# A change to a kernel

A Trainium2 kernel in raw Bass. Each change is traced through the code before it is run; then its result is given, and at the end why.

## The inputs

From the reference program:

~~~python
kernel_name = 'mk_conv_attn_hybrid_d2_conv_nchw512_r4_4c7895'
~~~

The reference program's inputs, by name, type and shape:

~~~text
x: float32 [4, 128, 16, 16]
L0_conv_wq: float32 [16, 128]
L0_conv_bq: float32 [16]
L0_conv_wk: float32 [16, 128]
L0_conv_bk: float32 [16]
L0_conv_wv: float32 [128, 128]
L0_conv_bv: float32 [128]
L0_conv_gamma: float32 [1]
L1_attn_Wk: float32 [128, 128]
L1_attn_Wq: float32 [128, 128]
L1_attn_Wv: float32 [128, 128]
L1_ffn_gate_w: float32 [8, 128]
L1_ffn_w1: float32 [8, 512, 128]
L1_ffn_b1: float32 [8, 512]
L1_ffn_w2: float32 [8, 128, 512]
L1_ffn_b2: float32 [8, 128]
~~~

## The kernel

This version passes the check below. Parts that the changes do not touch are left out, as marked.

~~~python
import numpy as np
import concourse.bass as bass
from concourse import mybir
from concourse.alu_op_type import AluOpType as ALU
from contextlib import ExitStack
B, C, H, W = 4, 128, 16, 16
TOK = H * W
T = B * TOK
HALF = T // 2
NHALF = T // HALF
C8 = C // 8
QK = 2 * C8
HEADS, DK = 8, 16
E, HID = 8, 512
MT = HID // 128
K2N = 2
K8 = W // K2N
WQ, W4 = 4, 4
TILES = HALF // 128
EPS = 1e-5
GR, HR = 4, 4
# ... lines 22 to 28 stand in the diff
    comb_rows_dram = nc.dram_tensor("comb_rows", (NHALF, E, HALF), f32, kind="Internal").ap()
    with ExitStack() as ctx:
        def sb(name, shape, dt=f32):
            return ctx.enter_context(nc.sbuf_tensor(name, shape, dt))
        def sem(name):
            return ctx.enter_context(nc.semaphore(name))
        cst = sb("cst", [128, CONSTS])
        ident, avg, cen = cst[:, ID0:ID0 + 128], cst[:, AVG0:AVG0 + 128], cst[:, CEN0:CEN0 + 128]
        ones_par = cst[:, ONE0:ONE0 + 64].rearrange("p (g c) -> p g c", g=2)
        row16 = cst[:, ROW0:ROW0 + 1]
        index = cst[:, INDEX0:INDEX0 + E]
        convw_sb = sb("convw_sb", [128, QK + C])
        convb_sb = sb("convb_sb", [96 + C8, 1])
        bv_sb = sb("bv_sb", [128, C])
        share = sb("share", [128, 128])
        gamma_sb = sb("gamma_sb", [128, 1])
        attw_sb = sb("attw_sb", [128, 5 * 128])
        gate_sb = sb("gate_sb", [128, E])
        b2_sb = sb("b2_sb", [128, E])
        b1_sb = sb("b1_sb", [128, E * MT])
        with ExitStack() as early:
            w1raw = [early.enter_context(nc.sbuf_tensor(f"w1raw{e}", [128, HID], f32)) for e in range(E)]
        w2h = [sb(f"w2h{e}", [128, HID], f32r) for e in range(E)]
        w1h = [sb(f"w1h{e}", [128, HID], f32r) for e in range(E)]
        w1l = [sb(f"w1l{e}", [128, HID], f32r) for e in range(E)]
        w2_sb = sb("w2_sb", [128, E, HID])
        x_sb = sb("x_sb", [128, T])
        t1 = sb("t1", [128, T])
# ... lines 57 to 62 stand in the diff
        combB = room[:, 0:4096].rearrange("p (e t) -> p e t", e=E)
        G = room[:, 4096:4096 + GR * HALF].rearrange("p (g t) -> p g t", g=GR)
        part = room[:, 6144:7168].rearrange("p (s t) -> p s t", s=2)
        A = room[:, 0:2048].rearrange("p (k w v) -> p w k v", k=K8, w=W)
        S = room[:, 2048:4096].rearrange("p (q w k v) -> p q w k v", q=WQ, w=W4, k=K8)
        vT = room[:, 4096:5120].rearrange("p (k c) -> p k c", c=C)
        cq = room[0:32 + C8, 5120:7168].rearrange("p (b w h k) -> p b w h k", b=B, w=W, h=H)
        ck = room[0:32 + C8, 7168:7680].rearrange("p (b n) -> p b n", b=B)
        nv, ny = (sb(n, [128, 2, TILES]) for n in ("nv", "ny"))
        half_power, euler = (sb(n, [128, TILES]) for n in ("half_power", "euler"))
        cmax = sb("cmax", [128, WQ, W4 * K8])
        csum = sb("csum", [128, WQ, W4, K8])
        crcp = sb("crcp", [128, WQ, W4, K8])
# ... lines 76 to 80 left out
        comb = sb("comb", [128, NHALF, TILES, E])
        combT = room[0:E, 7168:8192]
        x2h = sb("x2h", [128, T], f32r)
        x2l = sb("x2l", [128, T], f32r)
# ... lines 85 to 90 left out
        shared_probs = sb("shared_probs", [128, 2, 4, 2, TOK])
        pairs = sb("pairs", [128, 2, 4, TOK])
        with ExitStack() as early:
            first_probs = early.enter_context(nc.sbuf_tensor("first_probs", [128, 2, 4, 2, TOK], f32))
            first_nmx = early.enter_context(nc.sbuf_tensor("first_nmx", [128, 2, TILES, 128], f32))
            first_vpad = early.enter_context(nc.sbuf_tensor("first_vpad", [128, TILES, HEADS, 32], f32))
            first_kT = [early.enter_context(nc.sbuf_tensor(f"first_kT{g}", [128, HALF], f32)) for g in range(2)]
            first_qT = [early.enter_context(nc.sbuf_tensor(f"first_qT{g}", [128, HALF], f32)) for g in range(2)]
        Gh = sb("Gh", [128, GR, HALF], f32r)
        Gl = sb("Gl", [128, GR, HALF], f32r)
        w2l = [sb(f"w2l{e}", [128, HID], f32r) for e in range(E)]
        nmx, vpad = (first_nmx, other_nmx), (first_vpad, other_vpad)
# ... lines 103 to 108 stand in the diff
        w1_in, w2_in = [sem(f"w1_in{e}") for e in range(E)], [sem(f"w2_in{s}") for s in range(2)]
# ... lines 110 to 115 stand in the diff
        last_A_ready = sem("last_A_ready")
        conv_done, t1_ready = sem("conv_done"), sem("t1_ready")
        table_loaded = sem("table_loaded")
        centered, dev_ready, sq_ready = sem("centered"), sem("dev_ready"), sem("sq_ready")
        var_done, spread_done, rstd_ready, xn_ready = sem("var_done"), sem("spread_done"), sem("rstd_ready"), sem("xn_ready")
        spread_out, other_xn = sem("spread_out"), sem("other_xn")
        qkv_done, act_kq_ready, dve_kq_ready = sem("qkv_done"), sem("act_kq_ready"), sem("dve_kq_ready")
        v_done, v_ready, vzero = sem("v_done"), sem("v_ready"), sem("vzero")
        raw_done, max_ready = sem("raw_done"), sem("max_ready")
        nmT_done, nmT_ready = sem("nmT_done"), sem("nmT_ready")
        score_done, prob_ready, paired, pv_done = sem("score_done"), sem("prob_ready"), sem("paired"), sem("pv_done")
        sums_done = sem("sums_done")
        rcp_ready, att_ready, t2_ready = sem("rcp_ready"), sem("att_ready"), sem("t2_ready")
        logits_done, x2h_ready, x2l_ready = sem("logits_done"), sem("x2h_ready"), sem("x2l_ready")
        gstep, gap_ready, gexp_ready, comb_ready = sem("gstep"), sem("gap_ready"), sem("gexp_ready"), sem("comb_ready")
        onehot_ready, gsum_ready, grcp_ready = sem("onehot_ready"), sem("gsum_ready"), sem("grcp_ready")
        combT_done, combT_ready, comb_out = sem("combT_done"), sem("combT_ready"), sem("comb_out")
        combB_in = [sem(f"combB_in{e}") for e in range(E)]
        w2h_ready, w2l_ready = sem("w2h_ready"), sem("w2l_ready")
        g_high = {name: sem(f"g_high_{name}") for name in ("act", "dve")}
        g_low = sem("g_low")
        up_done, gelu_done, down_done = sem("up_done"), sem("gelu_done"), sem("down_done")
        part_ready, acc_done, out_sent = sem("part_ready"), sem("acc_done"), sem("out_sent")
        block = ctx.enter_context(nc.Block())
        def cols(p):
            return slice(p * HALF, (p + 1) * HALF)
# ... lines 142 to 147 left out
        VISITS = NHALF * E
        LAGS = [1] * 9 + [2, 3, 4, 2, 3, 4] + [5, 2, 3, 4] * 2 + [5, 2] + [3] * (MT * VISITS - 25)
        STEPS = MT * VISITS
        WEIGH_LAG = 9
        NORM_COLS = 2 * [slice(0, TOK), slice(TOK, HALF), slice(HALF, T)]
        CEN_BANK = [0, 1, 2, 2, 3, 4]
        VAR_BANK = [3, 5, 4, 6, 7, 5]
        OTHER_SPREAD_BANK = 2
        FIRST_KQ, SECOND_KQ = (6, 7, 5, 1), ((0, 0), (0, TOK), (1, 0), (1, TOK))
        KQ_BANK = (4, 5, 6, 7)
        V_BANK = [0, 2]
        WARM_BANK = [3, 4, 0, 1]
        U_BANK, Y_BANK, GATE_BANK = (0, 1), (2, 3), (3, 4)
        GATING = [0, 32]
        RAW0, RAW_STEPS, NORM = 2, 8, 27
        SCORES, ATTENDS = {11: 4, 15: 5, 19: 6, 23: 7}, {16: 2, 24: 3}
        LATE_SCORES = (19,)
        HEADS_AT = {0: (2, 3)}
# ... lines 166 to 172 stand in the diff
            return "dve" if n < ACT_HIGH else "act"
        def high_count(n):
            return sum(high_engine(k) == high_engine(n) for k in SPLIT if k <= n)
        def split_count(n):
            return sum(k <= n for k in SPLIT)
        def downs(n):
            return range(max(0, n - LAGS[n - 1]) if n else 0, n + 1 - LAGS[n])
        def part_of(tiles, g, rows, c):
            p = c.start // HALF
            return tiles[p][g][rows, c.start - p * HALF:c.stop - p * HALF]
        def probs_of(u):
            return (first_probs if u < 2 else shared_probs)[:, u % 2]
        def norm_tiles(n):
            cols = NORM_COLS[n]
            return range(cols.start // 128, cols.stop // 128)
        def paired_by(u, s):
            return 2 * sum(PAIRED[:u]) + s + 1
        def raw_slot(n):
            r = n - RAW0
            return (TILES + r // 2, r % 2) if 0 <= r < RAW_STEPS else None
        def weigh_visit(n):
            for k in range(VISITS):
                if n == MT * k + WEIGH_LAG - 2 * (k > E):
                    return k
            return None
        @block.sync
        def _(sp):
# ... lines 200 to 205 stand in the diff
                sp.dma_start(w1raw[e][:, :], w1[:, e * HID:(e + 1) * HID]).then_inc(w1_in[e], 16)
            sp.dma_start(gate_sb[:, :], gate).then_inc(cst_in, 16)
            sp.dma_start(b2_sb[:, :], b2).then_inc(cst_in, 16)
            sp.dma_start(b1_sb[:, :], b1).then_inc(cst_in, 16)
            def comb_everywhere(p, part):
                if part == 0:
                    sp.wait_ge(combT_ready, p + 1)
                    sp.dma_start(comb_rows_dram[p], combT[:, cols(p)]).then_inc(comb_out, 16)
                    sp.wait_ge(comb_out, 16 * (p + 1))
                for e in range(E)[part * E // 2:(part + 1) * E // 2]:
                    if p:
                        sp.wait_ge(part_ready, e + 1)
                    sp.dma_start(combB[:, e, :], comb_rows_dram[p, e, :].partition_broadcast(128))\
                        .then_inc(combB_in[e], 16)
            for e in range(2, E):
                sp.dma_start(w1raw[e][:, :], w1[:, e * HID:(e + 1) * HID]).then_inc(w1_in[e], 16)
            for n in range(2):
                half = slice(n * E // 2, (n + 1) * E // 2)
                sp.dma_start(w2_sb[:, half, :], w2[:, half, :]).then_inc(w2_in[n], 16)
            for p in range(NHALF):
                comb_everywhere(p, 0)
                comb_everywhere(p, 1)
            for p in range(NHALF):
                sp.wait_ge(acc_done, E * (p + 1))
                sp.dma_start(out[:, cols(p)], t2[:, cols(p)]).then_inc(out_sent, 16)
            sp.wait_ge(out_sent, 16 * NHALF)
        @block.gpsimd
        def _(pool):
            nc.gpsimd.memset(room[0:32 + C8, 5120:7680], 0.0).then_inc(czero, 1)
            nc.gpsimd.memset(half_power[:, :], -0.5)
            nc.gpsimd.memset(euler[:, :], float(np.exp(1.0))).then_inc(powers, 1)
            for p in range(NHALF):
                nc.gpsimd.memset(vpad[p][:, :, :, :], 0.0).then_inc(vzero, 1)
                nc.gpsimd.memset(nmx[p][:, :, :, :], 0.0).then_inc(vzero, 1)
            for q in range(WQ - 1):
                pool.wait_ge(crcp_ready, q + 1)
                a = A[:, q * W4:(q + 1) * W4, :, :]
                nc.gpsimd.tensor_tensor(a, a, crcp[:, q].unsqueeze(3).broadcast_to([128, W4, K8, W]), ALU.mult)\
# ... lines 244 to 255 left out
            def pair(u, s):
# ... lines 257 to 260 left out
                nc.gpsimd.tensor_tensor(pairs[:, u % 2, j, :], probs_of(u)[:, j, 0, :], probs_of(u)[:, j, 1, :],
                                        ALU.add).then_inc(paired, 1)
            def accumulate(k, s, p):
                pool.wait_ge(part_ready, k + 1)
                if not (isinstance(k, int) and k == 0):
                    pool.wait_ge(acc_done, k)
                nc.gpsimd.tensor_tensor(t2[:, cols(p)], t2[:, cols(p)], part[:, s, :], ALU.add).then_inc(acc_done, 1)
            def rstd(n):
                pool.wait_ge(nv_ready, n + 1)
                if n >= 2:
                    pool.wait_ge(spread_done, n - 1)
                k = len(norm_tiles(n))
                nc.gpsimd.tensor_tensor(ny[:, n % 2, 0:k], nv[:, n % 2, 0:k], half_power[:, 0:k], ALU.pow)\
                    .then_inc(rstd_ready, 1)
            def gate_exp(p):
                pool.wait_ge(gap_ready, p + 1)
                nc.gpsimd.tensor_tensor(g_exp[:, :], euler[:, :], g_gap[:, :], ALU.pow).then_inc(gexp_ready, 1)
# ... lines 278 to 286 stand in the diff
                low_weights(e)
            for u in range(3):
                for s in range(2):
                    pair(u, s)
            rstd(3)
            rstd(4)
            for n in range(STEPS):
                for p in range(NHALF):
                    if n == GATING[p] + G_EXP:
                        gate_exp(p)
                if n == NORM + 2:
                    rstd(5)
                if n in SCORES:
                    for s in range(2):
                        pair(SCORES[n], s)
# ... lines 302 to 305 left out
                        accumulate(k, k % 2, k // E)
            accumulate(VISITS - 2, 0, 1)
        @block.scalar
        def _(act):
            act.dma_start(convw_sb[:, :], convw).then_inc(convw_in, 16)
            act.dma_start(convb_sb[:, :], convb).then_inc(convb_in, 16)
            act.dma_start(gamma_sb[:, :], gamma.partition_broadcast(128)).then_inc(gamma_in, 16)
            act.wait_ge(tzero, 1)
            nc.scalar.activation(table[0:1, 0:1], table[0:1, 0:1], ACT.Exp).then_inc(table_loaded, 1)
            act.wait_ge(convb_in, 16)
            act.wait_ge(czero, 1)
            for p in range(NHALF):
# ... lines 318 to 324 stand in the diff
                act.wait_ge(shifted, q + 1)
                nc.scalar.activation(A[:, q * W4:(q + 1) * W4, :, :], S[:, q], ACT.Exp).then_inc(exp_ready, 1)
            def load_table(function):
                nc.scalar.activation(table[0:1, 0:1], cst[0:1, 0:1], function).then_inc(table_loaded, 1)
            def norm_square(n):
                c = NORM_COLS[n]
                act.wait_ge(centered, n + 1)
                nc.scalar.activation(sq[:, c], PS[:, CEN_BANK[n], 0:c.stop - c.start], ACT.Square).then_inc(sq_ready, 1)
            def norm_dev(n):
                c = NORM_COLS[n]
                nc.scalar.activation(dev[:, c], PS[:, CEN_BANK[n], 0:c.stop - c.start], ACT.Copy).then_inc(dev_ready, 1)
            def high_weights(e):
# ... lines 337 to 342 left out
            def high_gelu(n):
                act.wait_ge(gelu_done, n + 1)
                act.wait_ge(down_done, n - GR + 1)
                nc.scalar.activation(Gh[:, n % GR, :], G[:, n % GR, :], ACT.Copy)\
                    .then_inc(g_high["act"], 1)
            def heads_out(n, src, c):
                g = n // 2
                if n % 2 == 0:
                    nc.scalar.activation(part_of(kT, g, slice(None), c), src, ACT.Copy).then_inc(act_kq_ready, 1)
                else:
                    nc.scalar.activation(part_of(qT, g, slice(None), c), src, ACT.Identity, bias=row16).then_inc(act_kq_ready, 1)
            def first_heads(n):
# ... lines 355 to 361 stand in the diff
                act.wait_ge(qkv_done, 8 + n + 1)
                heads_out(n, PS[:, KQ_BANK[n], :], cols(1))
            def values_out(p):
                act.wait_ge(v_done, p + 1)
                act.wait_ge(vzero, 2 * (p + 1))
                dst = vpad[p][:, :, :, :].rearrange("p t h c -> p (t h c)")\
                    .rearrange("p (th r) -> p th r", r=64)
                src = PS[:, V_BANK[p], :].rearrange("p (th r) -> p th r", r=32)
                for par in range(2):
                    nc.scalar.activation(dst[:, :, 48 * par:48 * par + DK], src[:, :, DK * par:DK * (par + 1)], ACT.Copy)\
                        .then_inc(v_ready, 1)
            def exps(u, s):
# ... lines 374 to 381 left out
            def gelu(n):
# ... lines 383 to 385 left out
                if k in SPLIT:
                    act.wait_ge(g_low, split_count(k))
                elif k >= 0:
                    act.wait_ge(down_done, k + 1)
                nc.scalar.activation(G[:, n % GR, :], PS[:, U_BANK[n % 2], :], ACT.Gelu, bias=b1_sb[:, c:c + 1])\
                    .then_inc(gelu_done, 1)
            def conv_values_out(i):
                act.wait_ge(vT_done, i + 1)
                nc.scalar.activation(vT[:, 4 * i:4 * i + 4, :].rearrange("p a c -> p (a c)"), PS[:, 4 + i, :], ACT.Copy)\
                    .then_inc(vT_ready, 1)
            conv_exp(0)
            conv_exp(1)
# ... lines 398 to 405 stand in the diff
                norm_square(n)
            for n in range(2):
                norm_dev(n)
            norm_square(2)
            norm_dev(2)
# ... lines 411 to 420 stand in the diff
                for s in range(2):
                    exps(u, s)
            norm_square(3)
            norm_dev(3)
            norm_square(4)
            norm_dev(4)
            other_heads(0)
            load_table(ACT.Gelu)
            other_heads(1)
            for n in range(STEPS):
                if n in SCORES:
                    for s in range(2):
# ... lines 433 to 440 left out
                if n in HIGH_W2:
                    high_weights2(HIGH_W2[n])
                if n == NORM:
                    norm_square(5)
                    norm_dev(5)
        @block.vector
        def _(dve):
            nc.vector.memset(table[0:1, 0:1], 0.0).then_inc(tzero, 1)
            nc.vector.memset(spin.bitcast(f32), 0.0).then_inc(spin_ready, 1)
            nc.vector.memset(share[:, :], 1.0 / 128).then_inc(share_ready, 1)
            dve.wait_ge(convb_in, 16)
            dve.wait_ge(czero, 1)
# ... lines 453 to 462 stand in the diff
                nc.vector.tensor_reduce(cmax[:, q], e, AX.X, ALU.max).then_inc(cmax_ready, 1)
                dve.wait_ge(cmax_ready, q + 1)
                nc.vector.tensor_tensor(S[:, q].rearrange("p w k v -> p (w k) v"), e,
                                        cmax[:, q].unsqueeze(2).broadcast_to([128, W4 * K8, W]),
                                        ALU.subtract).then_inc(shifted, 1)
            def sums(q):
                dve.wait_ge(exp_ready, q + 1)
                nc.vector.tensor_reduce(csum[:, q], A[:, q * W4:(q + 1) * W4, :, :], AX.X, ALU.add)\
                    .then_inc(csum_ready, 1)
                dve.wait_ge(csum_ready, q + 1)
                nc.vector.reciprocal(crcp[:, q], csum[:, q]).then_inc(crcp_ready, 1)
            def scale(q):
                dve.wait_ge(crcp_ready, q + 1)
                a = A[:, q * W4:(q + 1) * W4, :, :]
                nc.vector.tensor_tensor(a, a, crcp[:, q].unsqueeze(3).broadcast_to([128, W4, K8, W]), ALU.mult)\
# ... lines 478 to 480 left out
            sums(0)
            shift(2)
            sums(1)
            shift(3)
            sums(2)
            sums(3)
# ... lines 487 to 489 left out
            def conv_add(n):
# ... lines 491 to 495 left out
                nc.vector.scalar_tensor_tensor(
                    t1[:, c].rearrange("p (b n) -> p b n", b=k), PS[:, 4 + b:4 + b + k, 0:TOK],
                    gamma_sb[:, 0:1], x_sb[:, c].rearrange("p (b n) -> p b n", b=k),
                    ALU.mult, ALU.add).then_inc(t1_ready, 1)
# ... lines 500 to 504 left out
            def norm_variance(n):
# ... lines 506 to 509 left out
                nc.vector.tensor_scalar(nv[:, n % 2, 0:k], PS[:, VAR_BANK[n], 0:k], EPS, None, ALU.add)\
                    .then_inc(nv_ready, 1)
            def norm_out(n):
                dve.wait_ge(dev_ready, n + 1)
                dve.wait_ge(spread_done, n + 1)
                c = NORM_COLS[n]
                nc.vector.tensor_tensor(xn[:, c], dev[:, c], PS[:, VAR_BANK[n], 0:c.stop - c.start],
                                        ALU.mult).then_inc(xn_ready, 1)
            def heads_out(n):
                g = n // 2
                dve.wait_ge(qkv_done, n + 1)
# ... lines 521 to 523 left out
                else:
                    nc.vector.tensor_scalar(part_of(qT, g, slice(None), c), src, row16, None, ALU.add).then_inc(dve_kq_ready, 1)
# ... lines 526 to 537 left out
            def image_max_rows(b):
                tok = slice(b * TOK, (b + 1) * TOK)
                for g in range(2):
                    bank, c = NMT_BANK[b][g]
                    dve.wait_ge(nmT_done, 2 * b + (2 if b == 0 else g + 1))
                    nc.vector.tensor_tensor(part_of(kT, g, slice(None), tok), part_of(kT, g, slice(None), tok), PS[:, bank, c:c + TOK], ALU.add)\
                        .then_inc(nmT_ready, 1)
            def max_rows():
                for g in range(2):
                    dve.wait_ge(nmT_done, 4 + g + 1)
                    nc.vector.tensor_tensor(part_of(kT, g, slice(None), cols(1)), part_of(kT, g, slice(None), cols(1)), PS[:, 4 + g, :], ALU.add)\
                        .then_inc(nmT_ready, 1)
            def attend(b):
# ... lines 551 to 558 left out
                nc.vector.tensor_tensor(t2[:, tok], t1[:, tok], att[:, b % 2, :], ALU.add).then_inc(t2_ready, 1)
# ... lines 560 to 584 left out
            def top_weights(p):
                dve.wait_ge(gexp_ready, p + 1)
                dve.wait_ge(onehot_ready, 2 * (p + 1))
                nc.vector.tensor_scalar(g_sum[:, :], g_exp[:, :], 1.0, None, ALU.add).then_inc(gsum_ready, 1)
# ... lines 589 to 591 left out
                then(nc.vector.tensor_tensor(g_oh1[:, :, :], g_oh1[:, :, :], g_oh2[:, :, :], ALU.add))
# ... lines 593 to 595 left out
            def comb_rows(p):
                dve.wait_ge(combT_done, p + 1)
                nc.vector.tensor_copy(combT[:, cols(p)], PS[0:E, GATE_BANK[p], :]).then_inc(combT_ready, 1)
            def high_gelu(n):
                dve.wait_ge(gelu_done, n + 1)
                if n == SPLIT0:
                    dve.wait_ge(pv_done, 4)
                    dve.wait_ge(sums_done, 4)
                if n >= SPLIT0 + GR:
# ... lines 605 to 610 left out
            def weigh(k):
# ... lines 612 to 615 left out
                nc.vector.scalar_tensor_tensor(part[:, k % 2, :], PS[:, Y_BANK[k % 2], :], b2_sb[:, k % E:k % E + 1],
                                               combB[:, k % E, :], ALU.add, ALU.mult).then_inc(part_ready, 1)
# ... lines 618 to 646 left out
            for n in range(STEPS):
# ... lines 648 to 662 left out
                for p in range(NHALF):
# ... lines 664 to 672 left out
                if n in SPLIT and n < ACT_HIGH:
                    high_gelu(n)
                if n in SPLIT:
                    low_gelu(n)
            weigh(VISITS - 1)
            dve.wait_ge(part_ready, VISITS)
            dve.wait_ge(acc_done, VISITS - 1)
            nc.vector.tensor_tensor(t2[:, cols(1)], t2[:, cols(1)], part[:, (VISITS - 1) % 2, :], ALU.add).then_inc(acc_done, 1)
        @block.tensor
        def _(pe):
            mm = nc.tensor.matmul
            def turn(count, bank=6):
                for _ in range(count):
                    mm(PS[:, bank, :], spin[:, 0:128], spin, start=True, stop=True)
            pe.wait_ge(spin_ready, 1)
            turn(5)
            pe.wait_ge(convw_in, 16)
# ... lines 690 to 706 stand in the diff
                        last = mm(PS[32 * b:32 * (b + 1), q, w * K8 * W:(w + 1) * K8 * W],
# ... lines 708 to 715 stand in the diff
                    if k % 4 == 1:
                        turn(1)
                last.then_inc(vT_done, 1)
            def conv_bias(i):
                if i == 0:
                    pe.wait_ge(share_ready, 1)
                    pe.wait_ge(bv_in, 16)
                mm(PS[:, 4 + i, :].rearrange("p (a c) -> p a c", c=C), share[:, :],
                   bv_sb[:, :].unsqueeze(1).broadcast_to([128, 4, C]), start=True, stop=False, skip_group_check=True)
            def conv_apply(g):
                if g == 0:
                    pe.wait_ge(vT_ready, 2)
# ... lines 728 to 730 left out
                for k in range(K8):
                    for b in range(B):
                        rows = slice(32 * b, 32 * (b + 1))
                        last = mm(PS[:, 4 + b, g * 128:(g + 1) * 128], vT[rows, k, :],
                                  A[rows, 8 * g:8 * (g + 1), k, :], start=(k == 0), stop=(k == K8 - 1))
                        if g and k == K8 - 1:
                            last.then_inc(conv_done, 1)
            def norm_center(n):
                c = NORM_COLS[n]
                if n < 3:
                    pe.wait_ge(t1_ready, n + 1)
                else:
                    pe.wait_ge(t2_ready, (1, 2, 4)[n - 3])
                mm(PS[:, CEN_BANK[n], 0:c.stop - c.start], cen, (t1 if n < 3 else t2)[:, c], start=True, stop=True)\
                    .then_inc(centered, 1)
            def norm_var(n):
                pe.wait_ge(sq_ready, n + 1)
                for j, t in enumerate(norm_tiles(n)):
                    last = mm(PS[:, VAR_BANK[n], j:j + 1], sq[:, t * 128:(t + 1) * 128], avg[:, 0:1],
                              start=True, stop=True)
# ... lines 751 to 756 stand in the diff
                last.then_inc(spread_done, 1)
            def project_first(n):
                if n == 0:
                    pe.wait_ge(xn_ready, 1)
                    pe.wait_ge(t1_ready, 3)
                if n == 2:
                    pe.wait_ge(xn_ready, 2)
                if n == 3:
                    pe.wait_ge(dev_ready, 2)
                w = 2 * (n % 2) + n // 2
                mm(PS[:, FIRST_KQ[n], 0:TOK], attw_sb[:, w * 128:(w + 1) * 128], xn[:, 0:TOK], start=True, stop=True)\
                    .then_inc(qkv_done, 1)
            def project_second(n):
                if n == 0:
# ... lines 771 to 780 stand in the diff
                    .then_inc(qkv_done, 1)
            def project_other(n):
                w = 2 * (n % 2) + n // 2
                mm(PS[:, KQ_BANK[n], :], attw_sb[:, w * 128:(w + 1) * 128], xn[:, cols(1)], start=True, stop=True)\
                    .then_inc(qkv_done, 1)
            def project_half(n, i):
                if n == 0 and i == 0:
                    pe.wait_ge(other_xn, 1)
                w, c = 2 * (n % 2) + n // 2, HALF + i * TOK
                last = mm(PS[:, KQ_BANK[n], i * TOK:(i + 1) * TOK], attw_sb[:, w * 128:(w + 1) * 128],
                          xn[:, c:c + TOK], start=True, stop=True)
                if i:
                    last.then_inc(qkv_done, 1)
            def warm(stage, count, n=HID):
                pe.wait_ge(w1h_ready, 1)
                for _ in range(count):
                    mm(PS[:, WARM_BANK[stage], 0:n], w1h[0][:, 0:128], w1h[0][:, 0:n], start=True, stop=True)
            def project_v(p):
# ... lines 799 to 805 stand in the diff
                              attw_sb[:, 512:640], start=True, stop=True)
                last.then_inc(v_done, 1)
            def head_rows(j):
                return slice(32 * j, 32 * j + 32)
            def raw_scores(t):
                b = t // 2
                if t == 0:
                    pe.wait_ge(act_kq_ready, 2)
                    pe.wait_ge(dve_kq_ready, 2)
                    pe.wait_ge(nv_ready, 3)
                else:
                    pe.wait_ge(max_ready, 2 * t - 1)
                if t == 1:
                    pe.wait_ge(spread_out, 1)
                if t == 2:
                    pe.wait_ge(act_kq_ready, 6)
                for g in range(2):
                    for j in range(4):
                        last = mm(PS[:, RAW_BANKS[t][j // 2][j % 2], g * TOK:(g + 1) * TOK],
                                  part_of(kT, g, head_rows(j), slice(t * 128, (t + 1) * 128)),
                                  part_of(qT, g, head_rows(j), slice(b * TOK, (b + 1) * TOK)), start=True, stop=True)
                        if g and j % 2:
                            last.then_inc(raw_done, 1)
            def raw_heads(t, g):
                if t == TILES and g == 0:
                    pe.wait_ge(act_kq_ready, 10)
# ... lines 832 to 834 left out
                for j in range(4):
                    last = mm(PS[:, 4 + j, 0:TOK], part_of(kT, g, head_rows(j), slice(t * 128, (t + 1) * 128)),
# ... lines 837 to 856 left out
            def scores(u, s):
# ... lines 858 to 870 left out
                for mt in range(2):
                    m = slice(b * TOK + mt * 128, b * TOK + (mt + 1) * 128)
                    for a, bank in enumerate(SCORE_BANKS[u][s]):
                        rows = head_rows(2 * s + a)
                        last = mm(PS[:, bank, mt * TOK:(mt + 1) * TOK], part_of(qT, g, rows, m), part_of(kT, g, rows, tok),
                                  start=True, stop=True)
                last.then_inc(score_done, 1)
            def scores_of_four(u):
# ... lines 879 to 884 left out
                for mt in range(2):
                    m = slice(b * TOK + mt * 128, b * TOK + (mt + 1) * 128)
                    for j in range(4):
                        last = mm(PS[:, 4 + j, mt * TOK:(mt + 1) * TOK], part_of(qT, g, head_rows(j), m),
# ... lines 889 to 891 left out
            def values(u):
                b, g = u // 2, u % 2
                pe.wait_ge(prob_ready, 2 * u + 2)
                if u == 0:
                    pe.wait_ge(max_ready, 4 * 2)
                if g == 0 and b >= 2:
                    pe.wait_ge(t2_ready, b)
                for mt in range(2):
                    for j in range(4):
                        last = mm(PS[head_rows(j), PV_BANK[b], 0:TOK], vpad[b // 2][:, 2 * (b % 2) + mt, 2 * j + g, :],
                                  probs_of(u)[:, j, mt, :], start=(g == 0 and mt == 0), stop=(g == 1 and mt == 1),
                                  skip_group_check=True)
                last.then_inc(pv_done, 1)
            def sums(u):
                b, g = u // 2, u % 2
                pe.wait_ge(prob_ready, 2 * u + 2)
                if PAIRED[u]:
                    pe.wait_ge(paired, paired_by(u, 1))
                if g == 0 and b >= 2:
                    pe.wait_ge(t2_ready, b)
                    pe.wait_ge(prob_ready, 4 * b + 4)
                for mt in range(1 if PAIRED[u] else 2):
                    for j in range(4):
                        addend = pairs[:, u % 2, j, :] if PAIRED[u] else probs_of(u)[:, j, mt, :]
                        last = mm(PS[head_rows(j), SUM_BANK[b], 0:TOK], ones_par[:, g, :], addend,
                                  start=(g == 0 and mt == 0), stop=(g == 1), skip_group_check=True)
                last.then_inc(sums_done, 1)
            def sums_of_two(u, s):
                b, g = u // 2, u % 2
                pe.wait_ge(prob_ready, 2 * u + s + 1)
                for mt in range(2):
                    for j in range(2 * s, 2 * s + 2):
                        last = mm(PS[head_rows(j), SUM_BANK[b], 0:TOK], ones_par[:, g, :], probs_of(u)[:, j, mt, :],
# ... lines 925 to 927 left out
            def logits(p):
                pe.wait_ge(xn_ready, 4 + p)
                for t in range(TILES):
                    last = mm(PS[:, GATE_BANK[p], t * E:(t + 1) * E], xn[:, p * HALF + t * 128:p * HALF + (t + 1) * 128],
# ... lines 932 to 938 left out
            def up(n):
# ... lines 940 to 947 left out
                mm(o, w1h[e][:, ms], x2h[:, cols(p)], start=True, stop=False)
                mm(o, w1l[e][:, ms], x2h[:, cols(p)], start=False, stop=False)
                if n % (MT * E) == 0:
                    pe.wait_ge(x2l_ready, p + 2)
                mm(o, w1h[e][:, ms], x2l[:, cols(p)], start=False, stop=True).then_inc(up_done, 1)
            def down(n):
                k, m = n // MT, n % MT
                e = k % E
                if m == 0:
# ... lines 957 to 962 left out
                    if k == 2:
                        pe.wait_ge(v_ready, 2 * NHALF)
                y, ms = PS[:, Y_BANK[k % 2], :], slice(m * 128, (m + 1) * 128)
                if n not in SPLIT:
                    pe.wait_ge(gelu_done, n + 1)
                    mm(y, w2_sb[:, e, ms], G[:, n % GR, :], start=(m == 0), stop=(m == MT - 1)).then_inc(down_done, 1)
# ... lines 969 to 972 left out
                mm(y, w2h[e][:, ms], Gh[:, n % GR, :], start=(m == 0), stop=False)
                mm(y, w2l[e][:, ms], Gh[:, n % GR, :], start=False, stop=False)
                pe.wait_ge(g_low, split_count(n))
                mm(y, w2h[e][:, ms], Gl[:, n % GR, :], start=False, stop=(m == MT - 1)).then_inc(down_done, 1)
# ... lines 977 to 987 left out
            conv_apply(1)
            pe.wait_ge(cst_in, 64)
            warm(0, 2)
            norm_center(0)
            norm_center(1)
            norm_var(0)
            norm_center(2)
            norm_var(1)
            warm(1, 1)
            norm_spread(0)
            norm_var(2)
            norm_spread(1)
# ... lines 1000 to 1008 stand in the diff
            project_second(3)
            project_v(0)
            raw_scores(2)
            image_max_transpose(0)
            raw_scores(3)
            for u in range(2):
                for s in range(2):
                    scores(u, s)
            image_max_transpose(1)
            values(0)
# ... lines 1019 to 1032 stand in the diff
            norm_center(4)
            norm_var(3)
            project_half(0, 1)
            norm_var(4)
            norm_spread(3)
            project_half(1, 0)
            norm_spread(4)
            project_half(1, 1)
            warm(3, 1)
            for n in range(STEPS):
                if raw_slot(n):
                    raw_heads(*raw_slot(n))
                if n in SCORES and n not in LATE_SCORES:
# ... lines 1046 to 1055 left out
                for p in range(NHALF):
# ... lines 1057 to 1067 left out
                if n in ATTENDS:
                    for u in (2 * ATTENDS[n], 2 * ATTENDS[n] + 1):
                        sums(u)
                        values(u)
                if n == NORM + 2:
                    norm_spread(5)
            for n in range(STEPS - LAGS[-1], STEPS):
                down(n)
def kernel(**inputs):
    import concourse.bacc as bacc
    from concourse.bass_utils import run_bass_kernel_spmd
    a = {k: np.asarray(v) for k, v in inputs.items()}
    def by_parity(w):
        w = w.reshape(C, HEADS // 2, 2, DK).transpose(0, 2, 1, 3)
        return np.pad(w, ((0, 0), (0, 0), (0, 0), (0, 32 - DK))).reshape(C, 256)
    consts = np.zeros((128, CONSTS), np.float32)
    consts[:, ID0:ID0 + 128] = np.eye(128)
    consts[:, AVG0:AVG0 + 128] = 1.0 / C
    consts[:, ONE0:ONE0 + DK] = 1.0
    consts[:, ONE0 + 32 + DK:ONE0 + 64] = 1.0
    consts[:, CEN0:CEN0 + 128] = np.eye(128) - 1.0 / C
    consts[:, ROW0] = np.arange(128) % 32 == DK
# ... lines 1090 to 1095 stand in the diff
        "bv": a["L0_conv_bv"],
        "gamma": a["L0_conv_gamma"],
        "attw": np.concatenate([by_parity(a["L1_attn_Wk"]), by_parity(a["L1_attn_Wq"]), a["L1_attn_Wv"]], axis=1),
        "gate": a["L1_ffn_gate_w"].T,
        "w1": a["L1_ffn_w1"].transpose(2, 0, 1).reshape(C, E * HID),
        "w2": a["L1_ffn_w2"].reshape(E, C, MT, 128).transpose(3, 0, 2, 1).reshape(128, E, HID),
        "b1": a["L1_ffn_b1"].reshape(E, MT, 128).transpose(2, 0, 1).reshape(128, E * MT),
        "b2": a["L1_ffn_b2"].T,
        "consts": consts,
    }
    arrays = {k: np.ascontiguousarray(v) for k, v in arrays.items()}
    nc = bacc.Bacc("TRN2", target_bir_lowering=False, num_devices=1)
    args = [nc.dram_tensor(k, v.shape, mybir.dt.from_np(v.dtype), kind="ExternalInput").ap()
            for k, v in arrays.items()]
    out = nc.dram_tensor("out", (C, T), mybir.dt.float32, kind="ExternalOutput").ap()
    hybrid_program(nc, *args, out)
    r = run_bass_kernel_spmd(nc, [arrays], core_ids=[0])
    return r.results[0]["out"].reshape(C, B, H, W).transpose(1, 0, 2, 3)
~~~

## The check

Each version is built for the chip and then run in the instruction-level simulator with its race detector on. The run must end, and the outputs must be finite and agree with the reference within bounds. A version can fail by a data race, a semaphore race, a deadlock, NaN or inf, wrong values, a read of memory that it has not written, or a refusal by the build. The simulator fills memory that was never written with NaN and refuses most reads of bytes that still belong to an earlier tile. The race detector takes semaphore waits and drains, with what follows from them, as order. Queue order serves between TensorE's matmuls and transposes, except in the row-tile case below; on another engine it does not order a compute instruction's write after an earlier compute instruction's read, whatever the distance. It also counts as data races, when nothing orders them, two engines on one PSUM bank and 32-partition quadrant, reads included; two matmuls from different row tiles of one tiling mode into one bank and quadrant; and two Pool instructions in which different Q7 cores both read or both write the same 16 partitions, the cores being counted from each operand's start partition. A wait on an engine's compute instruction covers its earlier compute instructions. Most reads of SBUF or PSUM bytes last written under another tensor's name are refused, padding included.

## Change 1, to the kernel above

~~~diff
--- before.py
+++ after.py
@@ -22,7 +22,7 @@
 BIG = 1e38
 W2_ORDER = [3, 4, 5, 6, 7, 0, 1, 2]
 ID0, AVG0, CEN0, ONE0, ROW0, INDEX0, CONSTS = 0, 128, 256, 384, 448, 449, 457
-def hybrid_program(nc, x_in, convw, convb, bv, gamma, attw, gate, w1, w2, b1, b2, consts, out):
+def hybrid_program(nc, x_in, xk_in, convw, convb, bv, gamma, attw, gate, w1, w2, b1, b2, consts, out):
     f32, f32r = mybir.dt.float32, mybir.dt.float32r
     ACT = mybir.ActivationFunctionType
     AX = mybir.AxisListType
@@ -57,6 +57,7 @@
         t2 = x_sb
         xn = sb("xn", [128, T])
         dev = sb("dev", [128, T])
+        x_k = dev[:, :].rearrange("c (k n) -> c k n", k=K8)
         sq = sb("sq", [128, T])
         table = sb("table", [1, 1])
         room = sb("room", [128, 8192])
@@ -103,6 +104,7 @@
         kT, qT = (first_kT, other_kT), (first_qT, other_qT)
         PS = ctx.enter_context(nc.psum_tensor("PS", [128, 8, 512], f32))
         x_in_s = [sem(f"x_in{p}") for p in range(NHALF)]
+        xk_in_s = sem("xk_in")
         nv_ready, powers = sem("nv_ready"), sem("powers")
         convb_in, bv_in, czero, tzero = sem("convb_in"), sem("bv_in"), sem("czero"), sem("tzero")
         convw_in, attw_in, cst_in = sem("convw_in"), sem("attw_in"), sem("cst_in")
@@ -110,6 +112,7 @@
         w1h_ready, w1l_ready = sem("w1h_ready"), sem("w1l_ready")
         gamma_in, share_ready, spin_ready = sem("gamma_in"), sem("share_ready"), sem("spin_ready")
         proj_done, cq_ready, ck_ready = sem("proj_done"), sem("cq_ready"), sem("ck_ready")
+        act_cq_ready = sem("act_cq_ready")
         vT_done, vT_ready, energy_done = sem("vT_done"), sem("vT_ready"), sem("energy_done")
         cmax_ready, shifted, exp_ready = sem("cmax_ready"), sem("shifted"), sem("exp_ready")
         csum_ready, crcp_ready, A_ready = sem("csum_ready"), sem("crcp_ready"), sem("A_ready")
@@ -166,7 +169,7 @@
         VALUES_AT = 10
         G_LOGITS, G_ORDER, G_EXP, G_WEIGHTS, G_ROWS = 0, 1, 2, 2, 4
         SPLIT0, ACT_HIGH = 3 * MT, 24
-        SPLIT = [n for n in range(SPLIT0, STEPS) if n not in (17, 18)]
+        SPLIT = [n for n in range(SPLIT0, STEPS) if n not in (18, 22)]
         HIGH_W2 = {n: e for n, e in enumerate(W2_ORDER)}
         LOW_W2 = {n + 1: e for n, e in enumerate(W2_ORDER)}
         def high_engine(n):
@@ -200,6 +203,7 @@
             for p in range(NHALF):
                 sp.dma_start(x_sb[:, cols(p)], x_in[:, cols(p)]).then_inc(x_in_s[p], 16)
             sp.dma_start(bv_sb[:, :], bv.partition_broadcast(128)).then_inc(bv_in, 16)
+            sp.dma_start(dev[:, :], xk_in).then_inc(xk_in_s, 16)
             sp.dma_start(cst[:, :], consts).then_inc(cst_in, 16)
             sp.dma_start(attw_sb[:, :], attw).then_inc(attw_in, 16)
             for e in range(2):
@@ -278,9 +282,8 @@
             pool.wait_ge(powers, 1)
             rstd(0)
             rstd(1)
+            rstd(2)
             for e in range(E):
-                if e == 1:
-                    rstd(2)
                 if e == 7:
                     pool.wait_ge(spread_out, 1)
                     nc.gpsimd.tensor_tensor(xn[:, cols(1)], dev[:, cols(1)], sq[:, cols(1)], ALU.mult).then_inc(other_xn, 1)
@@ -318,7 +321,7 @@
                 act.wait_ge(proj_done, p + 1)
                 pair = slice(2 * p, 2 * p + 2)
                 nc.scalar.activation(cq[0:C8, pair, :, :, 0].rearrange("c b w h -> c (b w h)"), PS[64:64 + C8, p, :],
-                                     ACT.Identity, bias=convb_sb[64:64 + C8, 0:1]).then_inc(cq_ready, 1)
+                                     ACT.Identity, bias=convb_sb[64:64 + C8, 0:1]).then_inc(act_cq_ready, 1)
                 nc.scalar.activation(ck[32:32 + C8, pair, :], PS[32:32 + C8, p, 0:TOK].rearrange("c (b n) -> c b n", b=2),
                                      ACT.Identity, bias=convb_sb[32:32 + C8, 0:1]).then_inc(ck_ready, 1)
             def conv_exp(q):
@@ -355,7 +358,7 @@
                 act.wait_ge(qkv_done, n + 1)
                 heads_out(n, PS[:, FIRST_KQ[n], 0:TOK], NORM_COLS[0])
             def second_heads(n):
-                act.wait_ge(qkv_done, 4 + n + 1)
+                act.wait_ge(qkv_done, 6 if n < 2 else 8)
                 bank, c = SECOND_KQ[n]
                 heads_out(n, PS[:, bank, c:c + TOK], NORM_COLS[1])
             def other_heads(n):
@@ -398,8 +401,8 @@
             high_weights(0)
             conv_exp(2)
             conv_values_out(0)
+            conv_values_out(1)
             conv_exp(3)
-            conv_values_out(1)
             for e in range(1, E):
                 high_weights(e)
             for n in range(2):
@@ -411,10 +414,9 @@
             act.wait_ge(cst_in, 64)
             for n in range(2):
                 first_heads(n)
-            second_heads(0)
             act.wait_ge(spread_done, 3)
             nc.scalar.activation(sq[:, cols(1)], PS[:, OTHER_SPREAD_BANK, :], ACT.Copy).then_inc(spread_out, 1)
-            for n in range(1, 4):
+            for n in range(4):
                 second_heads(n)
             values_out(0)
             for u in range(4):
@@ -453,10 +455,12 @@
             for p in range(NHALF):
                 dve.wait_ge(proj_done, p + 1)
                 pair = slice(2 * p, 2 * p + 2)
-                nc.vector.tensor_scalar(cq[32:32 + C8, pair, :, :, 1].rearrange("c b w h -> c (b w h)"),
-                                        PS[96:96 + C8, p, :], convb_sb[96:96 + C8, 0:1], None, ALU.add).then_inc(cq_ready, 1)
                 nc.vector.tensor_scalar(ck[0:C8, pair, :], PS[0:C8, p, 0:TOK].rearrange("c (b n) -> c b n", b=2),
                                         convb_sb[0:C8, 0:1], None, ALU.add).then_inc(ck_ready, 1)
+                dve.wait_ge(act_cq_ready, p + 1)
+                nc.vector.tensor_scalar(cq[32:32 + C8, pair, :, :, 1].rearrange("c b w h -> c (b w h)"),
+                                        PS[64:64 + C8, p, :], convb_sb[64:64 + C8, 0:1], None, ALU.add)\
+                    .then_inc(cq_ready, 1)
             def shift(q):
                 e = PS[:, q, :].rearrange("p (g v) -> p g v", v=W)
                 dve.wait_ge(energy_done, q + 1)
@@ -690,17 +694,17 @@
             for p in range(NHALF):
                 pe.wait_ge(x_in_s[p], 16)
                 x2 = x_sb[:, cols(p)].rearrange("c (b g n) -> c g b n", b=2, g=K2N)
-                for g in range(K2N):
-                    mm(PS[64 + 32 * g:64 + 32 * g + C8, p, :].rearrange("c (b w h) -> c b w h", b=2, w=W),
-                       convw_sb[:, 0:C8], x_sb[:, cols(p)].rearrange("c (b h w) -> c b w h", b=2, h=H),
-                       start=True, stop=True)
+                mm(PS[64:64 + C8, p, :].rearrange("c (b w h) -> c b w h", b=2, w=W),
+                   convw_sb[:, 0:C8], x_sb[:, cols(p)].rearrange("c (b h w) -> c b w h", b=2, h=H),
+                   start=True, stop=True)
                 for g in range(K2N):
                     last = mm(PS[32 * g:32 * g + C8, p, 0:TOK].rearrange("c (b n) -> c b n", b=2), convw_sb[:, C8:QK],
                               x2[:, g], start=True, stop=True)
                 last.then_inc(proj_done, 1)
             def energy(q):
                 if q == 0:
-                    pe.wait_ge(cq_ready, 2 * NHALF)
+                    pe.wait_ge(act_cq_ready, NHALF)
+                    pe.wait_ge(cq_ready, NHALF)
                     pe.wait_ge(ck_ready, 2 * NHALF)
                 for w in range(W4):
                     for b in range(B):
@@ -708,8 +712,9 @@
                                   cq[:, b, W4 * q + w, :, :].rearrange("c h k -> c (h k)"), ck[:, b, :],
                                   start=True, stop=True)
                 last.then_inc(energy_done, 1)
-            x_k = x_sb[:, :].rearrange("c (n k) -> c k n", k=K8)
             def conv_values(i):
+                if i == 0:
+                    pe.wait_ge(xk_in_s, 16)
                 for k in range(4 * i, 4 * i + 4):
                     last = mm(PS[:, 4 + i, (k % 4) * C:(k % 4 + 1) * C], x_k[:, k, :], convw_sb[:, QK:QK + C],
                               start=False, stop=True, skip_group_check=True)
@@ -751,6 +756,8 @@
                 last.then_inc(var_done, 1)
             def norm_spread(n):
                 pe.wait_ge(rstd_ready, n + 1)
+                if n == 2:
+                    pe.wait_ge(dev_ready, 3)
                 for j in range(len(norm_tiles(n))):
                     last = nc.tensor.transpose(PS[:, OTHER_SPREAD_BANK if n == 2 else VAR_BANK[n], j * 128:(j + 1) * 128],
                                                ny[:, n % 2, j:j + 1].broadcast_to([128, 128]), ident)
@@ -771,10 +778,6 @@
                     pe.wait_ge(xn_ready, 2)
                 if n == 2:
                     pe.wait_ge(dve_kq_ready, 2)
-                if n == 1:
-                    pe.wait_ge(act_kq_ready, 3)
-                if n == 3:
-                    pe.wait_ge(act_kq_ready, 5)
                 w = 2 * (n % 2) + n // 2
                 bank, c = SECOND_KQ[n]
                 mm(PS[:, bank, c:c + TOK], attw_sb[:, w * 128:(w + 1) * 128], xn[:, TOK:HALF], start=True, stop=True)\
@@ -799,7 +802,7 @@
                 if p:
                     pe.wait_ge(part_ready, 1)
                 else:
-                    pe.wait_ge(act_kq_ready, 6)
+                    pe.wait_ge(act_kq_ready, 4)
                 for t in range(TILES):
                     last = mm(PS[:, V_BANK[p], t * 128:(t + 1) * 128],
                               xn[:, p * HALF + t * 128:p * HALF + (t + 1) * 128],
@@ -1000,9 +1003,9 @@
             pe.wait_ge(attw_in, 16)
             for n in range(4):
                 project_first(n)
+            norm_spread(2)
+            raw_scores(0)
             project_second(0)
-            raw_scores(0)
-            norm_spread(2)
             project_second(1)
             raw_scores(1)
             project_second(2)
@@ -1019,14 +1022,14 @@
             scores(2, 0)
             scores(2, 1)
             sums(0)
+            sums(1)
             scores(3, 0)
             scores(3, 1)
-            sums(1)
             values(1)
             sums(2)
-            values(2)
             sums_of_two(3, 0)
             sums_of_two(3, 1)
+            values(2)
             values(3)
             norm_center(3)
             project_half(0, 0)
@@ -1090,6 +1093,7 @@
     consts[:, INDEX0:INDEX0 + E] = np.arange(E)
     arrays = {
         "x": a["x"].reshape(B, C, TOK).transpose(1, 0, 2).reshape(C, T),
+        "xk": a["x"].reshape(B, C, TOK // K8, K8).transpose(1, 3, 0, 2).reshape(C, T),
         "convw": np.concatenate([a["L0_conv_wq"].T, a["L0_conv_wk"].T, a["L0_conv_wv"].T], axis=1),
         "convb": np.concatenate([np.pad(v, (0, 32 - C8)) for v in (a["L0_conv_bk"], a["L0_conv_bk"], a["L0_conv_bq"])]
                                 + [a["L0_conv_bq"]])[:, None],
~~~

### Trace

1. The hunks, in order.
- a. New argument `xk_in`; view `x_k` of `dev`, (k n) with k=8; semaphores `xk_in_s`, `act_cq_ready`.
- b. `SPLIT` excludes 18, 22 instead of 17, 18.
- c. SP: DMA `xk_in` into `dev`.
- d. Pool: `rstd(2)` moves before the `low_weights` loop.
- e. ACT's cq write increments `act_cq_ready`.
- f. `second_heads` waits `qkv_done` 6 or 8.
- g. `conv_values_out(1)` goes before `conv_exp(3)`.
- h. ACT: the spread copy goes before all four `second_heads`.
- i. DVE: ck first, then a wait on `act_cq_ready`, then cq from `PS[64:80]` into `cq[32:48]`.
- j. PE: one q matmul per p; `energy` waits change; `conv_values` waits `xk_in_s`.
- k. `norm_spread(2)` waits `dev_ready` 3.
- l. `project_second` loses `act_kq_ready` 3 and 5; `project_v(0)` waits 4 instead of 6.
- m. PE order: `norm_spread(2)`, `raw_scores(0)`, `project_second(0)`; `sums(1)` earlier, `values(2)` later.
- n. Host array `xk`.

2. Layout of `xk`. K8 = 8. The old view gave `x_k[c,k,n] = x[c, 8n+k]`, n = 32b + j. The host reshape (B,C,32,8), transposed (1,3,0,2), gives (C,k,B,j): column 128k + 32b + j holds token 256b + 8j + k. Both agree. `xk` is second in `arrays`, matching `xk_in`. Both sides are f32, so the SP DMA does not cast.

3. Is `dev` overwritten while PE reads it? The DMA writes under the name `dev`, and `conv_values(0)` waits `xk_in_s` 16. ACT's `conv_values_out(1)` waits `vT_done` 2, which follows the last read of `x_k`. `norm_dev(0)` comes later on ACT, so its write is ordered.

4. Conv projections, banks p = 0, 1. ACT reads quadrants 2 (`PS[64:80]`) and 1. DVE reads quadrant 0, then quadrant 2 after `act_cq_ready` p+1, so the shared quadrant is serialised. ACT and DVE write cq on partitions 0:16 and 32:48. The DVE input and its scalar both start at 64; `convb` rows 64:80 hold bq, as rows 96:112 did. `energy(0)` waits ACT 2, DVE `cq_ready` 2 and `ck_ready` 4, the full totals of each, before it writes bank 0. The removed matmul carried no wait or increment.

5. Hunk g. `conv_values_out(1)` now blocks `conv_exp(3)` until `vT_done` 2. `conv_values` waits only for `xk_in_s` in the printed lines, and `exp_ready` still counts 1 to 4 in q order. The call order on PE (lines 977 to 987) is left out. No cycle shows.

6. `rstd(2)`. It waits `nv_ready` 3 and `spread_done` 1. `norm_var(2)` needs `sq_ready` 3, which ACT gives without any `rstd`; `norm_spread(0)` needs only `rstd_ready` 1. The write to `ny` slot 0 follows `spread_done` 1. `norm_spread(2)` writes bank 2, read by `norm_dev(2)` (CEN_BANK[2] = 2); `dev_ready` 3 orders that read and covers `norm_square(2)`.

7. Deadlock in the new PE order? `norm_spread(2)` needs `rstd_ready` 3 and `dev_ready` 3; neither depends on later PE work. `raw_scores(0)` needs `act_kq_ready` 2 (`first_heads` 0, 1) and `dve_kq_ready` 2. ACT then waits `spread_done` 3, already given, and `qkv_done` 6, reached at `project_second(1)`. `raw_scores(1)` waits `spread_out` 1, given before that. `project_v(0)` needs `act_kq_ready` 4 (`second_heads` 0, 1). `raw_scores(2)` needs 6, after `qkv_done` 8. Every wait is reachable.

8. Banks 0 and 1. `SECOND_KQ` puts n = 0, 1 in bank 0 and n = 2, 3 in bank 1. The Trainium skill, "PSUM — Partial Sum Buffer", states that two engines in one bank and quadrant collide even on disjoint columns. ACT reads bank 0 only after `qkv_done` 6 (both writes) and bank 1 only after 8, which replaces the two removed waits. `project_v(0)` writes V_BANK[0] = 0 after `act_kq_ready` 4, the two reads of bank 0. Bank 0's earlier readers, `norm_square(0)` and `norm_dev(0)`, precede `dev_ready` 3. Bank 1's reader, DVE `heads_out(3)`, precedes `dve_kq_ready` 2.

9. Does `raw_scores(1)` hit a bank ACT still reads? `RAW_BANKS` is left out. Its wait on `spread_out` 1 used to cover `second_heads(0)` as well, and the removed `act_kq_ready` 3 did too. Now ACT may read bank 0 during `raw_scores(1)`. In the passing order bank 0 columns 256:512 held unread `project_second(1)` output at that point, and the raw matmuls write columns 0:512 of four banks; with `max_ready` 1 freeing only two banks, bank 0 there would destroy that output. So bank 0 is not among them.

10. `raw_scores(0)` now follows `norm_spread(2)`, with bank 2 unread. Is bank 2 in `RAW_BANKS[0]`? In the passing order `norm_spread(2)` wrote bank 2 directly after `raw_scores(0)` with no `max_ready` wait, so it is not. Bank 0 held unread `project_second(0)` output during `raw_scores(0)` there, so bank 0 is not either. Banks 3 and 4: `norm_out(0)` precedes `xn_ready`, and `norm_variance(2)` precedes `nv_ready` 3, both waited.

11. `sq[:, cols(1)]` copy on ACT. It overwrites what `norm_var(2)` read. It waits `spread_done` 3, a later PE instruction, which covers that read.

12. `SPLIT`. n = 17 becomes split, n = 22 unsplit. `high_count` and `split_count` are computed from the list: split_count(17) = 6, (21) = 9, (22) = 9, (23) = 10. `gelu(n)` guards slot n % 4 by `g_low` or `down_done` according to membership of k. For `gelu(26)`, k = 22 needs `down_done` 23. With LAGS[24] = 2, `downs(24)` = range(24 − 5, 23) includes 22, since LAGS[23] = 5, so PE issues it in time. DVE's `high_gelu(21)` reuses `Gh` slot 1, now read by `down(17)`; its guard after `if n >= SPLIT0 + GR` is left out. ACT's `high_gelu(26)` waits `down_done` 23, which covers the slot's last split user, 14.

13. `sums(1)` before `scores(3, ·)`. It waits `prob_ready` 4 and possibly `paired`, both from u = 1 work already issued. `scores(3)` lines are left out; `exps(3)` writes `shared_probs`, not `first_probs`. `sums(1)` now finishes before `scores(3, ·)`. `values(2)` after `sums_of_two(3, ·)`: `values` and `sums` each keep their own order, so `pv_done` and `sums_done` counts are unchanged. `values(2)` still opens the b = 1 group with `start=True` before `values(3)`, and its `prob_ready` 6 wait is met. `PV_BANK` and `SUM_BANK` are left out; `values(1)` still precedes these writes.

14. Weighing. No printed line shows an unordered access, an ambiguous wait or a cycle. The riskiest new access is ACT reading bank 0 while PE runs on; `qkv_done` 6 closes its start and `act_kq_ready` 4 closes its end. The open points are left-out guards around `SPLIT` and the attention banks. The forecast is a pass.

Verdict before the run: it passes the check (chance of passing: 77 in 100).

### Result

The version passed the check. It also gave the right result on a Trainium2 chip.

## Why change 1 passed

A near version failed with a data race:

~~~text
PsumBankConflict: PSUM bank conflict (core 0): PE WRITE(PS) and the earlier Activation READ(PS) both use PSUM bank 2, partitions 0-31, and nothing orders them: the earlier instruction is Activation instruction #28 and engine PE is only synchronized with Activation instructions through #27.
Prior Instruction I-311 : ACT Activation out=[dt.float32@dev_set+512:[[1024, 128], [1, 512]]] in=[dt.float32@PS_set+1024:[[4096, 128], [1, 512]], 0, 1, 0] func=ActivationFunctionType.Copy  update:S[dev_ready]++1
[cut]
~~~

From that version to this one:

~~~diff
--- before.py
+++ after.py
@@ -757,4 +757,6 @@
             def norm_spread(n):
                 pe.wait_ge(rstd_ready, n + 1)
+                if n == 2:
+                    pe.wait_ge(dev_ready, 3)
                 for j in range(len(norm_tiles(n))):
                     last = nc.tensor.transpose(PS[:, OTHER_SPREAD_BANK if n == 2 else VAR_BANK[n], j * 128:(j + 1) * 128],
~~~

The weakest place is PSUM bank 2. `norm_center(2)` fills it (`CEN_BANK[2]` = 2), ACT reads it in `norm_square(2)` and `norm_dev(2)`, and `norm_spread(2)` overwrites it as `OTHER_SPREAD_BANK`. The deciding rule comes from the message and the Trainium skill, "PSUM — Partial Sum Buffer": two engines in one bank and quadrant need a semaphore between them.

Before the change, `norm_spread(2)` followed `raw_scores(0)`. Its `pe.wait_ge(act_kq_ready, 2)` waits on `first_heads`, which ACT runs after `norm_dev(2)`, so it covered that read. The change moves `norm_spread(2)` ahead of `raw_scores(0)` and loses this cover. `project_first(3)` waits only `dev_ready` 2, and `sq_ready` 3 covers only `norm_square(2)`. The added `pe.wait_ge(dev_ready, 3)` restores the order.

The near version lacks only that wait. In its message, I-311 is a Copy that increments `dev_ready`. It reads 512 columns at `PS_set+1024` (bank 2 × 512) into `dev_set+512`, so it is `norm_dev(2)`. PE was synchronized through #27, likely `norm_square(2)`, one short of #28. The PE write is cut from the message. In the printed PE order the first write to bank 2 after `norm_center(2)` is the first transpose of `norm_spread(2)`, the place where the wait was added. Left unordered, it could collide with the copy or overwrite centred values before they are read. The near version on a chip: not run.

The trace in hindsight. Step 6 decided it: bank 2 is read by `norm_dev(2)`, and `dev_ready` 3 orders that read before `norm_spread(2)`. The trace did not name the earlier cover, `act_kq_ready` 2 in `raw_scores(0)`, and step 14 ranked bank 0 as riskiest, while the near run failed on bank 2.

Steps 5, 12 and 13 rested on left-out lines: the PE call order, the `high_gelu` guard, `PV_BANK` and `SUM_BANK`. Steps 6 to 8 assumed unprinted `high_weights` waits and DVE order. Steps 9 and 10 inferred `RAW_BANKS` from the earlier order. The pass settles these doubts for this version.

To carry over. When a PE write to a reused PSUM bank moves earlier in the queue, list the waits it jumps over and check whether one of them was the only order after the bank's last ACT or DVE read. Count the reader's semaphore up to that last read, not the one before it.
